# A change to a kernel

A Trainium2 kernel in raw Bass. Each change is traced through the code before it is run; then its result is given, and at the end why.

## The inputs

From the reference program:

~~~python
kernel_name = 'mk_decoder_preln_d1_seqx_r8_245d09'
~~~

The reference program's inputs, by name, type and shape:

~~~text
x: float32 [8, 256, 128]
ctx_1024: float32 [8, 512, 128]
mask_Bx1xSxS2_bf1: bool [8, 1, 256, 512]
L0_attn_Wq: float32 [128, 128]
L0_attn_Wk: float32 [128, 128]
L0_attn_Wv: float32 [128, 128]
L0_attn_Wo: float32 [128, 128]
L0_xattn_Wq: float32 [128, 128]
L0_xattn_bq: float32 [128]
L0_xattn_Wk: float32 [128, 128]
L0_xattn_bk: float32 [128]
L0_xattn_Wv: float32 [128, 128]
L0_xattn_bv: float32 [128]
L0_xattn_Wo: float32 [128, 128]
L0_xattn_bo: float32 [128]
L0_ffn_keys: float32 [16, 128]
L0_ffn_w1: float32 [16, 512, 128]
L0_ffn_b1: float32 [16, 512]
L0_ffn_w2: float32 [16, 128, 512]
L0_ffn_b2: float32 [16, 128]
L0_ffn_rw: float32 [16, 128]
L0_ffn_rb: float32 [16]
~~~

## The kernel

This version passes the check below. Parts that the changes do not touch are left out, as marked.

~~~python
from contextlib import ExitStack
import numpy as np
import concourse.bass as bass
from concourse import mybir
F32 = mybir.dt.float32
F32R = mybir.dt.float32r
BF16 = mybir.dt.bfloat16
U8 = mybir.dt.uint8
ALU = mybir.AluOpType
ACT = mybir.ActivationFunctionType
AX = mybir.AxisListType.X
P = 128
B, N, D = 8, 256, 128
M = 512
H, HD = 16, 8
TN, TM = N // P, M // P
NT = B * TN
R, G = 4, H // 4
GP = G // 2
E, TOPK, FF = 16, 4, 512
FC = FF // P
EPS = 1e-5
BIG = float(2.0 ** 100)
DENOM_MIN = 1e-6
SCALE = 1.0 / float(np.sqrt(HD))
WEIGHTS = ("wqT_s", "wkT_s", "wvT_s", "woT_s")
WEIGHTS_X = ("wqT_x", "wkT_x", "wvT_x", "woT_x", "bq_x", "bk_x", "bv_x", "bo_x")
def wait(eng, sem, value, apart=None):
    if not isinstance(value, int) or value > 0:
        eng.wait_ge(sem, value)
        if apart is not None:
            eng.sem_inc(apart, 1)
class Chain:
    def __init__(self, eng, sem, apart=None):
        self.apart = apart
        self.eng, self.sem, self.base, self.n, self.loop0, self.per = eng, sem, 0, 0, None, None
# ... lines 37 to 47 left out
        self.base, self.n, self.per = b * per + self.loop0, 0, per
    def leave(self, b):
        assert self.n == self.per, (self.n, self.per)
        self.base, self.n = (b + 1) * self.per + self.loop0, 0
    def end(self, batches):
        self.base, self.n, self.loop0 = self.loop0 + batches * self.per, 0, None
def decoder_block(nc, a, out):
    with ExitStack() as ctx:
        def sb(name, shape, dt=F32):
            return ctx.enter_context(nc.sbuf_tensor(name, shape, dt))
        def sem(name):
            return ctx.enter_context(nc.semaphore(name))
        X = sb("X", [P, NT, D])
        ident = sb("ident", [P, P])
        ident_bf = sb("ident_bf", [P, P], BF16)
        ident_r = sb("ident_r", [P, P], F32R)
        halves = sb("halves", [P, 2])
        sel = sb("sel", [P, R * 9])
# ... lines 66 to 72 left out
        OnT = sb("OnT", [P, N])
        OT = sb("OT", [P, 2, N])
        HIq = sb("HIq", [P, NT, D], F32R)
        LOq = sb("LOq", [P, NT, D])
        def arena(phase):
            top = ctx.enter_context(ExitStack())
            return top, lambda name, shape, dt=F32: top.enter_context(
                nc.sbuf_tensor(f"{phase}_{name}", [P] + list(shape), dt))
        def ps(name, shape):
            return ctx.enter_context(nc.psum_tensor(name, [P] + shape, F32))
        slot = [ps(f"slot{i}", [2, 512]) for i in range(2)]
        tps = [ps(f"tps{i}", [512]) for i in range(2)]
        ops = ps("ops", [2, N])
        bps = ps("bps", [512])
        apart_g, apart_a, apart_s, apart_v = sem("apart_g"), sem("apart_a"), sem("apart_s"), sem("apart_v")
# ... lines 88 to 101 left out
        b_full, b_used, s_done = sem("b_full"), sem("b_used"), sem("s_done")
# ... lines 103 to 127 left out
        def ln_copy(act, xnT, k):
            for q in range(4):
                act.wait_ge(xt_full, 4 * k + q + 1)
                act.copy(xnT[:, 512 * q:512 * q + 512], slot[q // 2][:, q % 2, :]).then_inc(xt_rdy, 1)
# ... lines 132 to 134 left out
        at = [0]
# ... lines 136 to 156 left out
        UQ, UK = sS("UQ", [TN, H, 32], F32R), sS("UK", [TN, H, 32], F32R)
# ... lines 158 to 163 left out
        S_ITEMS = ("UK01", "UK23", "UQ01", "GQ", "GK01", "GK23", "UQ23")
        STI = len(S_ITEMS)
        topS.close()
        topX, sX = arena("X")
        XNx = sX("XN", [NT, D])
        xnTx = sX("xnT", [NT * P])
        QX = sX("QX", [NT, D])
        wq_x, wkv_x, wo_x = sX("wq", [D]), sX("wkv", [2 * D]), sX("wo", [D])
        bq_x, bkv_x, bo_x = sX("bq", [D]), sX("bkv", [2 * D]), sX("bo", [D])
        CT = sX("CT", [2, TM, D])
# ... lines 174 to 198 stand in the diff
        kw, ksq, lc = sF("kw", [E]), sF("ksq", [E]), sF("lc", [E])
        ones = sF("ones", [P])
        iota_i, iota_f = sF("iota_i", [E], mybir.dt.int32), sF("iota_f", [E])
        LG, EX, PICK, EQ = (sF(n, [NT, E]) for n in ("LG", "EX", "PICK", "EQ"))
        TOP, TOPI, TOPF = sF("TOP", [NT, 8]), sF("TOPI", [NT, 8], mybir.dt.uint32), sF("TOPF", [NT, 8])
        SM, RS = sF("SM", [NT]), sF("RS", [NT])
        WT, WTT = sF("WT", [NT, E]), sF("WTT", [512])
# ... lines 206 to 214 left out
        wtt_full, wtt_rdy, bo_full, bo_used = sem("wtt_full"), sem("wtt_rdy"), sem("bo_full"), sem("bo_used")
        ew_in, ew2_in = ([sem(f"{n}_in{i}") for i in range(2)] for n in ("ew", "ew2"))
# ... lines 217 to 267 stand in the diff
            x_t = a["x"].rearrange("b (t p) d -> p (b t) d", p=P)
            for q in range(4):
                sp.dma_start(X[:, 4 * q:4 * q + 4, :], x_t[:, 4 * q:4 * q + 4, :]).then_inc(x_in, 16)
            for j, n in enumerate(WEIGHTS[:3]):
                sp.dma_start(wqkv[:, j * D:(j + 1) * D], a[n]).then_inc(w_in, 16)
            sp.dma_start(wo_s[:, :], a["woT_s"]).then_inc(w_in, 16)
            sp.wait_ge(o_full, GP * (B - 1))
            sp.dma_start(wq_x[:, :], a["wqT_x"]).then_inc(wx_in, 16)
            sp.dma_start(wkv_x[:, 0:D], a["wkT_x"]).then_inc(wx_in, 16)
            sp.dma_start(wkv_x[:, D:2 * D], a["wvT_x"]).then_inc(wx_in, 16)
            sp.dma_start(wo_x[:, :], a["woT_x"]).then_inc(wx_in, 16)
            for dst, n in ((bq_x[:, :], "bq_x"), (bkv_x[:, 0:D], "bk_x"), (bkv_x[:, D:2 * D], "bv_x"),
                           (bo_x[:, :], "bo_x")):
                sp.dma_start(dst, a[n].partition_broadcast(P)).then_inc(wx_in, 16)
            ctx_t = a["ctx"].rearrange("b (t p) d -> b p t d", p=P)
            m_t = a["mask"].rearrange("b (t p) m -> b p t m", p=P)
            mT_t = a["maskT"].rearrange("b (t p) q -> b p t q", p=P)
# ... lines 285 to 308 stand in the diff
            w2_t = a["w2T"].rearrange("e (c p) d -> e p c d", p=P)
            def load_expert(e, p):
                wait(sp, y_full, (e - 1) * TB, apart_s)
                sp.dma_start(W1[:, p], a["w1T"][e]).then_inc(ew_in[p], 16)
                sp.dma_start(W2[:, p], w2_t[e]).then_inc(ew2_in[p], 16)
# ... lines 314 to 334 left out
        def _(g):
# ... lines 336 to 338 left out
            ch.link(g.affine_select(out=ident[:, :], in_=ident[:, :], compare_op=ALU.not_equal, fill=1.0,
                                    base=0, pattern=[[-1, P]], channel_multiplier=1))
# ... lines 341 to 379 left out
            def body(b, p, with_front, with_back, with_end):
                for h in range(H):
                    if with_front and h == 4:
                        query_tiles(b + 1)
                    if with_front and h == 12:
                        if not (isinstance(b, int) and b + 2 >= B):
                            key_tiles(b + 2)
                        value_tiles(b + 1, 1 - p)
                    g.wait_ge(root_rdy, b * H + h + 1)
                    g.tensor_tensor(Y[:, p, h], Y[:, p, h], Zr[:, h % ZR], ALU.add).then_inc(f_rdy, 1)
# ... lines 390 to 394 left out
            g.wait_ge(b_used, 3 * B + 1)
# ... lines 396 to 398 left out
            ch.step(g.memset(KF[:].bitcast(F32)[:, :, :, 24:26], 1.0))
            for p in range(2):
                ch.step(g.memset(VX[:, p, :, :, 8:9], 1.0))
            ch.sync()
            g.sem_inc(x_const, 1)
# ... lines 404 to 409 stand in the diff
                        g.tensor_copy(QF[:, tt, hs, f:f + 8],
# ... lines 411 to 440 stand in the diff
            g.sem_inc(rt_const, 1)
        @block.scalar
        def _(act):
            act.wait_ge(cst, 1)
            ln_scalar(act, 0)
            ln_copy(act, xnT, 0)
            for t in range(0, NT, 2):
                act.wait_ge(qkv_full, t + 1)
                act.copy(QKV[:, t, :], tps[0][:, 0:3 * D]).then_inc(qkv_even, 1)
# ... lines 450 to 457 left out
            def masked(dst, src, sem):
                for v in range(2):
                    ins = act.activation(dst[:, v], src, ACT.Copy, scale=halves[:, v:v + 1])
                ins.then_inc(sem, 1)
            def front_copy(b, p, n):
# ... lines 463 to 465 left out
                src = tps[n % 2]
# ... lines 467 to 480 left out
            def body(b, p, with_front, with_back, with_end):
# ... lines 482 to 496 left out
            def weights(b, p, half, between):
                act.preload_act_table_set("natural_log_exp_and_others")
                for j in range(2):
# ... lines 500 to 504 left out
                    act.wait_ge(ln_rdy, b * G + g + 1)
                    act.activation(v, v, ACT.Exp, scale=-1.0).then_inc(w_rdy, 1)
                    between(2 * j + 1)
            def out_copy(b, q):
                act.wait_ge(o_full, b * GP + q + 1)
                wait(act, b_full, b * 4 + 1 if q else b * 4 - 2)
                act.copy(OT[:, :, :], ops[:, :, :]).then_inc(o_rdy, 1)
            def back(b, p):
                weights(b, p, 1, lambda k: None)
# ... lines 514 to 555 stand in the diff
                act.wait_ge(xt_full, 8 + q + 1)
                act.copy(xnTf[:, cols], slot[q // 2][:, q % 2, :]).then_inc(xt_rdy, 1)
                act.copy(xTh[:, cols], slot[q // 2][:, q % 2, :]).then_inc(xt_high, 1)
            act.wait_ge(ex_in, 1)
            act.activation(EX[:], EX[:], ACT.Exp).then_inc(ex_rdy, 1)
# ... lines 561 to 583 left out
        def _(pe):
# ... lines 585 to 595 left out
            def front_item(b, p, n):
# ... lines 597 to 601 left out
                dst, what = tps[n % 2], S_ITEMS[n]
                if what[0] == "U":
                    src = UK if what[1] == "K" else UQ
# ... lines 605 to 620 left out
            def scores(b, p, h):
                g, r, v = h // R, h % R // 2 * 64, h % 2
                rg, vg = h // 8 * 64, h // R % 2
                if h in (0, 2, 8):
                    pe.wait_ge(s_tused, b * STI + STI - {0: 2, 2: 1, 8: 0}[h])
                wait(pe, u_used, b * H + h - 1)
                for kt in range(TN):
                    pe.matmul(slot[h % 2][:, 0, kt * N:(kt + 1) * N], UKT[r:r + 64, p, g, kt * P:(kt + 1) * P],
                              UQT[r:r + 64, v, g, :], start=True, stop=True)
                for kt in range(TN):
                    ins = pe.matmul(slot[h % 2][:, 1, kt * N:(kt + 1) * N],
                                    GKT[rg:rg + 64, p, h % 4, kt * P:(kt + 1) * P], GQT[rg:rg + 64, p, vg, :],
                                    start=True, stop=True)
                ins.then_inc(u_full, 1)
            def product(b, p, j):
# ... lines 636 to 649 left out
            def turn(b, q):
                if q == 0:
                    pe.wait_ge(b_used, b * 3 + 1)
                pe.wait_ge(o_rdy, b * GP + q + 1)
                for g in (0, 1):
                    for tt in range(TN):
                        ins = pe.matmul(bps[:, tt * 144 + (2 * q + g) * 36:tt * 144 + (2 * q + g + 1) * 36],
                                        OT[:, g, tt * P:(tt + 1) * P], sel[:, :], start=True, stop=True)
                ins.then_inc(b_full, 1)
            def back_at(b, p, k):
                product(b, p, k)
                if k == 5:
                    turn(b, 0)
            def end_at(b, k):
                if k == 0:
                    turn(b, 1)
                if k == 1:
                    pe.wait_ge(b_used, b * 3 + 2)
                    for tt in range(TN):
                        ins = pe.transpose(bps[:, tt * P:(tt + 1) * P], On[:, tt, :], ident[:, :])
                    ins.then_inc(b_full, 1)
                if k == 2:
                    pe.wait_ge(b_used, b * 3 + 3)
                    for tt in range(TN):
                        ins = pe.matmul(bps[:, tt * P:(tt + 1) * P], OnT[:, tt * P:(tt + 1) * P], wo_s[:, :],
                                        start=True, stop=True)
                    ins.then_inc(b_full, 1)
            def body(b, p, with_front, with_back, with_end):
                for h in range(H):
                    scores(b, p, h)
                    if h < 2:
                        front_item(b, p, STI - 2 + h)
                    if with_end and h in END_AT:
                        end_at(b - 2, END_AT.index(h))
                    for k, at in enumerate(BACK_AT):
                        if with_back and h == at:
                            back_at(b - 1, 1 - p, k)
                    if with_front:
                        for n in range(STI - 2):
                            if h == FRONT_AT[n]:
                                front_item(b + 1, 1 - p, n)
            def back(b, p):
                for k in range(3):
                    end_at(b - 1, k)
                for k in range(2 * G):
                    back_at(b, p, k)
# ... lines 696 to 727 stand in the diff
                    for j in range(2):
                        for t in range(TN):
# ... lines 730 to 814 stand in the diff
                for t in range(4):
                    ins = pe.matmul(tps[q % 2][:, t * P:(t + 1) * P], xnTx[:, (4 * q + t) * P:(4 * q + t + 1) * P],
# ... lines 817 to 834 stand in the diff
            pe.matmul(bps[:, 0:E], ones[:, :], ksq[:, :], start=True, stop=True).then_inc(ks_full, 1)
            logits = ops[:, :, :].rearrange("p a n -> p (a n)")
            for t in range(NT):
                pe.wait_ge(xt_rdy, 8 + t // 4 + 1)
                ins = pe.matmul(logits[:, t * E:(t + 1) * E], xnTf[:, t * P:(t + 1) * P], kw[:, :], start=True, stop=True)
# ... lines 840 to 854 left out
            def hidden(i, j):
# ... lines 856 to 860 left out
                cols = slice(tb * 512, (tb + 1) * 512)
# ... lines 862 to 902 left out
        def _(dve):
# ... lines 904 to 908 left out
            Q, K = (QKV[:, :, j * D:(j + 1) * D] for j in range(2))
# ... lines 910 to 948 left out
            def back_at(b, k):
# ... lines 950 to 982 left out
            def body(b, p, with_front, with_back, with_end):
                for h in range(H):
# ... lines 985 to 996 left out
                    if with_end and h in (3, 7, 11):
                        back_at(b - 2, (h - 3) // 4)
            def back(b, p):
                for e in (b - 1, b):
                    for k in range(3):
                        back_at(e, k)
            norm_features(0)
            factor(0, 0)
# ... lines 1005 to 1093 stand in the diff
                dve.tensor_tensor(QX[:, 4 * q:4 * q + 4, :], tps[q % 2][:, :].rearrange("p (t d) -> p t d", d=D),
                                  bq_x[:, :].unsqueeze(1).broadcast_to([P, 4, D]), ALU.add).then_inc(qx_used, 1)
            dve.wait_ge(qx_used, 4)
            dve.wait_ge(xn_rdy, 2 * NT)
            ch.link(dve.tensor_copy(HIq[:], QX[:]))
            ch.step(dve.tensor_tensor(LOq[:], QX[:], HIq[:].bitcast(F32), ALU.subtract))
            ch.step(dve.tensor_tensor(X[:], X[:], bo_x[:, :].unsqueeze(1).broadcast_to([P, NT, D]), ALU.add))
# ... lines 1101 to 1125 stand in the diff
                dve.wait_ge(ew_in[p], i * 16 + 16)
                wait(dve, y_full, (e - 1) * TB)
                dve.tensor_copy(W1h[:, p], W1[:, p]).then_inc(w1_high, 1)
                dve.wait_ge(w1_high, e + 1)
                dve.tensor_tensor(W1l[:, p], W1[:, p], W1h[:, p].bitcast(F32), ALU.subtract).then_inc(w1_parts, 1)
# ... lines 1131 to 1135 left out
            for q in range(4):
                cols = slice(512 * q, 512 * q + 512)
# ... lines 1138 to 1158 left out
            for j in range(TOPK):
                dst = EQ if j else PICK
# ... lines 1161 to 1175 left out
            def add(e, k, tb, prior):
# ... lines 1177 to 1225 left out
~~~

## The check

Each version is built for the chip and then run in the instruction-level simulator with its race detector on. The run must end, and the outputs must be finite and agree with the reference within bounds. A version can fail by a data race, a semaphore race, a deadlock, NaN or inf, wrong values, a read of memory that it has not written, or a refusal by the build. The simulator fills memory that was never written with NaN and refuses most reads of bytes that still belong to an earlier tile.

## Change 1, to the kernel above

~~~diff
--- before.py
+++ after.py
@@ -174,25 +174,27 @@
         ctxT = sX("ctxT", [M])
         KV = sX("KV", [TM, D])
         QF, KF = sX("QF", [TN, H, 32], F32R), sX("KF", [TM, H, 32], F32R)
-        QFT, QFT2 = sX("QFT", [2, G, N], F32R), sX("QFT2", [2, G, N], F32R)
+        QFT, QFT2 = sX("QFT", [G, N], F32R), sX("QFT2", [G, N], F32R)
         KFT = sX("KFT", [2, G, M], F32R)
         VX = sX("VX", [2, TM, H, 32])
         M8, MT8 = sX("M8", [2, TN, M], U8), sX("MT8", [2, TM, N], U8)
         MB, MBT = sX("MB", [2, TN, M], BF16), sX("MBT", [2, TM, N], BF16)
         MX = sX("MX", [TN, H])
-        W = sX("W", [4, TM, N])
+        WR = 8
+        W = sX("W", [WR, TM, N])
+        OTX = sX("OT", [2, 2, N])
         VST = sX("VST", [TM, D])
         junk = sX("junk", [TN, M], BF16)
         topX.close()
         qx_full, qx_used, q_prep = sem("qx_full"), sem("qx_used"), sem("q_prep")
         wx_in, x_const = sem("wx_in"), sem("x_const")
         c_in, m_in, mt_in = ([sem(f"{n}_in{i}") for i in range(2)] for n in ("c", "m", "mt"))
-        x_tfull, x_tact, x_tdve = sem("x_tfull"), sem("x_tact"), sem("x_tdve")
+        t_full, t_act, t_dve = sem("t_full"), sem("t_act"), sem("t_dve")
         k_rdy, kf_rdy, qf_rdy, q2_rdy = sem("k_rdy"), sem("kf_rdy"), sem("qf_rdy"), sem("q2_rdy")
         qmax_rdy, rec_rdy = sem("qmax_rdy"), sem("rec_rdy")
         mb_rdy, mbt_rdy, vx_rdy = sem("mb_rdy"), sem("mbt_rdy"), sem("vx_rdy")
         mx_full, mx_rdy, e_full, e_rdy = sem("mx_full"), sem("mx_rdy"), sem("e_full"), sem("e_rdy")
-        pv_head, xo_rdy, xb_full, xb_used = sem("pv_head"), sem("xo_rdy"), sem("xb_full"), sem("xb_used")
+        pv_done, xo_rdy = sem("pv_done"), sem("xo_rdy")
         topF, sF = arena("F")
         XNf, xnTf = sF("XN", [NT, D]), sF("xnT", [NT * P])
         keysT, rwT, rb_b = sF("keysT", [E]), sF("rwT", [E]), sF("rb", [E])
@@ -217,51 +219,36 @@
         w1_parts, w1_high, xt_high, xt_parts = sem("w1_parts"), sem("w1_high"), sem("xt_high"), sem("xt_parts")
         h_full, h_rdy, y_full, y_used = sem("h_full"), sem("h_rdy"), sem("y_full"), sem("y_used")
         out_done = sem("out_done")
-        X_FIRST = [(n, 0) for n in range(9)] + [(0, 1), (1, 1), (2, 1), (9, 0), (3, 1), (4, 1), (7, 1), (5, 1)]
-        X_FIRST_AT = (0, 2, 4, 9, 10, 11, 13, 14)
-        X_BODY = ((10, 0, 1), (6, 1, 2), (0, 2, 3), (1, 2, 5), (8, 1, 6), (2, 2, 7), (9, 1, 10),
-                  (3, 2, 12), (4, 2, 13), (7, 2, 14), (5, 2, 15))
-        XI = len(X_BODY)
-        def by(items):
-            d = sum(it[0] in (1, 2) for it in items)
-            return len(items) - d, d
-        def x_before(b):
-            return X_FIRST + [(n, c + i) for i in range(b) for n, c, _ in X_BODY if c + i < B]
-        (X_A0, X_D0), (XA, XD) = by(X_FIRST), by(X_BODY)
-        def x_acts(b):
-            return by(x_before(b))[0] if isinstance(b, int) else b * XA + X_A0
-        class XItem:
-            def __init__(self, i, b=None, p=0):
-                if b is None:
-                    (self.n, self.c), before, base = X_FIRST[i], X_FIRST[:i], (0, 0, 0)
-                elif isinstance(b, int):
-                    self.n, self.c = X_BODY[i][0], b + X_BODY[i][1]
-                    before = x_before(b) + [x for x in X_BODY[:i] if x[1] + b < B]
-                    base = (0, 0, 0)
-                else:
-                    self.n, self.c = X_BODY[i][0], b + X_BODY[i][1]
-                    before = X_FIRST + list(X_BODY) * p + list(X_BODY[:i])
-                    base = tuple((b - p) * x for x in (XI, XA, XD))
-                self.p = self.c % 2 if b is None else (p + X_BODY[i][1]) % 2
-                self.bank = tps[len(before) % 2]
-                last, (acts, dves) = before[-2:], by(before)
-                self.k, self.act = base[0] + len(before), base[1] + acts
-                if len(last) < 2:
-                    self.bank_free = (x_tact, 0)
-                elif last[0][0] in (1, 2):
-                    self.bank_free = (x_tdve, base[2] + dves - (last[1][0] in (1, 2)))
-                else:
-                    self.bank_free = (x_tact, base[1] + acts - (last[1][0] not in (1, 2)))
-        def x_items(b, h, nxt, nxt2):
-            return [i for i, (n, c, at) in enumerate(X_BODY) if at == h and (c == 0 or (nxt, nxt2)[c - 1])]
-        def x_batches(eng, body):
-            body(0, 0, True, True)
-            with eng.Fori(0, 2) as i:
-                for k in (1, 2):
-                    body(i * 2 + k, k % 2, True, True)
-            body(B - 3, 1, True, True)
-            body(B - 2, 0, True, False)
-            body(B - 1, 1, False, False)
+        HS = H
+        E_BANKS = (slot[0], slot[1])
+        BANKS = {"t": bps[:, :], "m0": tps[0][:, :], "m1": tps[1][:, :], "e0": slot[0][:, 0, :],
+                 "e1": slot[0][:, 1, :], "e2": slot[1][:, 0, :], "e3": slot[1][:, 1, :]}
+        T_FIRST = ((("ctx", 0), "m0"), (("kv0", 0), "m1"), (("kv1", 0), "m0"))
+        ROUND = ("e0", "e1", "e2", "e3", "t")
+        T_NEXT = tuple((x, ROUND[i % 5]) for i, x in enumerate(
+            (("k0", 0), ("q0", 0), ("k1", 0), ("k2", 0), ("q1", 0), ("k3", 0), ("ctx", 1), ("kv0", 1), ("kv1", 1),
+             ("k0", 1), ("k1", 1), ("s0", 0), ("k2", 1), ("q0", 1))))
+        T_NEXT_AT = (-1, -1, -1, -1, -1, 0, 0, 1, 3, 6, 7, 9, 11, 13)
+        T_LOOP = (("s1", 0, 0), ("k3", 1, 1), ("ctx", 2, 2), ("turn", -1, 3), ("kv0", 2, 4), ("q1", 1, 5),
+                  ("tr", -1, 6), ("kv1", 2, 7), ("proj", -1, 8), ("s0", 1, 10), ("k0", 2, 11), ("k1", 2, 12),
+                  ("q0", 2, 13), ("k2", 2, 14))
+        T_TAIL = ("turn", "tr", "proj")
+        ON_DVE = ("kv0", "kv1", "turn", "tr", "proj")
+        def t_loop(b):
+            return [((n, b + d), hs) for n, d, hs in T_LOOP if 0 <= b + d < B]
+        T_ORDER = (list(T_FIRST) + list(T_NEXT) + [(x, "t") for b in range(B) for x, _ in t_loop(b)]
+                   + [((n, B - 1), "t") for n in T_TAIL])
+        T_AT = {x: i for i, (x, _) in enumerate(T_ORDER)}
+        def t_count(i):
+            on_dve = T_ORDER[i][0][0] in ON_DVE
+            return (t_dve if on_dve else t_act), sum((x[0] in ON_DVE) == on_dve for x, _ in T_ORDER[:i + 1])
+        def t_emptied(*x):
+            return t_count(T_AT[x])
+        def t_bank(*x):
+            return BANKS[T_ORDER[T_AT[x]][1]]
+        def t_before(*x):
+            same = [i for i in range(T_AT[x]) if T_ORDER[i][1] == T_ORDER[T_AT[x]][1]]
+            return t_count(same[-1]) if same else (t_act, 0)
         block = ctx.enter_context(nc.Block())
         @block.sync
         def _(sp):
@@ -285,24 +272,16 @@
             for c in range(2):
                 sp.dma_start(CT[:, c], ctx_t[c]).then_inc(c_in[c], 16)
             sp.wait_ge(b_used, 3 * B + 1)
-            def load(c, p):
-                if isinstance(c, int):
-                    done = {0: 0, 1: 0, 2: 1, 3: X_FIRST.index((0, 1)) + 1}[c]
-                else:
-                    done = c * XI + (len(X_FIRST) + 3 - 4 * XI)
-                if not (isinstance(c, int) and c < 2):
-                    wait(sp, x_tfull, done, apart_s)
+            for c in range(B):
+                p = c % 2
+                if c >= 2:
+                    sp.wait_ge(t_full, T_AT["ctx", c - 2] + 1)
                     sp.dma_start(CT[:, p], ctx_t[c]).then_inc(c_in[p], 16)
-                wait(sp, mb_rdy, c - 1, apart_s)
+                wait(sp, mb_rdy, c - 1)
                 sp.dma_start(M8[:, p], m_t[c]).then_inc(m_in[p], 16)
-                wait(sp, mbt_rdy, c - 1, apart_s)
+                wait(sp, mbt_rdy, c - 1)
                 sp.dma_start(MT8[:, p], mT_t[c]).then_inc(mt_in[p], 16)
-            for c in range(4):
-                load(c, c % 2)
-            with sp.Fori(2, B // 2) as i:
-                for p in range(2):
-                    load(i * 2 + p, p)
-            sp.wait_ge(xb_used, 3 * B)
+            sp.wait_ge(*t_emptied("proj", B - 1))
             for dst, src in ((keysT[:, :], a["keysT"]), (rwT[:, :], a["rwT"]), (rb_b[:, :], a["rb"].partition_broadcast(P)),
                              (B1[:], a["b1"]), (b2_sb[0:E, :], a["b2"])):
                 sp.dma_start(dst, src).then_inc(rw_in, 16)
@@ -404,6 +383,8 @@
             def heads(x):
                 return x.rearrange("p t (h d) -> p t h d", d=HD)
             def q_features(c, half):
+                if c:
+                    g.wait_ge(t_full, T_AT[("s0", "s1")[half], c - 1] + 1)
                 cols, hs = slice(64 * half, 64 * half + 64), slice(8 * half, 8 * half + 8)
                 for tt in range(TN):
                     for f, src in ((0, HQ), (8, HQ), (16, LOq)):
@@ -411,30 +392,27 @@
                                       src[:, bass.ts(c, TN)][:, tt, cols].rearrange("p (h d) -> p h d", d=HD)
                                       ).then_inc(qf_rdy, 1)
             def k_features(c):
-                wait(g, k_rdy, c * 2 + 2, apart_g)
+                if c:
+                    g.wait_ge(t_full, T_AT["k3", c - 1] + 1)
+                g.wait_ge(k_rdy, c * 2 + 2)
                 g.tensor_copy(KF[:, :, :, 0:8], heads(KV[:, :, :])).then_inc(kf_rdy, 1)
-                wait(g, kf_rdy, c * 3 + 1, apart_g)
+                g.wait_ge(kf_rdy, c * 3 + 1)
                 g.tensor_copy(KF[:, :, :, 16:24], KF[:, :, :, 0:8]).then_inc(kf_rdy, 1)
-                g.tensor_tensor(KF[:, :, :, 8:16], heads(KV[:, :, :]), KF[:].bitcast(F32)[:, :, :, 0:8], ALU.subtract).then_inc(kf_rdy, 1)
+                g.tensor_tensor(KF[:, :, :, 8:16], heads(KV[:, :, :]), KF[:].bitcast(F32)[:, :, :, 0:8],
+                                ALU.subtract).then_inc(kf_rdy, 1)
             k_features(0)
             g.wait_ge(q_prep, 1)
             q_features(0, 0)
             q_features(0, 1)
-            g.wait_ge(x_tfull, X_FIRST.index((6, 0)) + 1)
             k_features(1)
-            g.wait_ge(x_tfull, X_FIRST.index((9, 0)) + 1)
             q_features(1, 0)
-            def body(b, p, nxt, nxt2):
-                if nxt:
-                    wait(g, x_tfull, XItem(0, b).k + 1, apart_g)
+            for b in range(B):
+                if b + 1 < B:
                     q_features(b + 1, 1)
-                if nxt2:
-                    wait(g, x_tfull, XItem(1, b).k + 1, apart_g)
+                if b + 2 < B:
                     k_features(b + 2)
-                    wait(g, x_tfull, XItem(6, b).k + 1, apart_g)
                     q_features(b + 2, 0)
-            x_batches(g, body)
-            g.wait_ge(xb_used, 3 * B)
+            g.wait_ge(*t_emptied("proj", B - 1))
             ch.step(g.memset(ones[:, :], 1.0))
             ch.link(g.iota(iota_i[:, :], pattern=[[1, E]], base=0, channel_multiplier=0))
             ch.link(g.tensor_copy(iota_f[:, :], iota_i[:, :]))
@@ -514,42 +492,49 @@
                 for q in range(GP):
                     out_copy(b, q)
             batches(act, front, body, back)
-            def copy_item(it):
-                n, p, src = it.n, it.p, it.bank[:, :]
-                wait(act, x_tfull, it.k + 1, apart_a)
-                if n < 7:
-                    act.copy(ctxT[:, :] if n == 0 else KFT[:, p, n - 3, :], src).then_inc(x_tact, 1)
+            def t_copy(n, c):
+                src = t_bank(n, c)
+                act.wait_ge(t_full, T_AT[n, c] + 1)
+                if n == "ctx":
+                    ins = act.copy(ctxT[:, :], src)
+                elif n[0] == "k":
+                    ins = act.copy(KFT[:, c % 2, int(n[1]), :], src)
                 else:
-                    g = (n - 7) % 2 * 2
-                    masked((QFT if n < 9 else QFT2)[:, :, g:g + 2, :], src.rearrange("p (g n) -> p g n", g=2), x_tact)
-            def out_copy(b, q):
-                wait(act, pv_head, b * H + 8 * (q + 1), apart_a)
-                wait(act, xb_full, b * 4 + 1 if q else b * 4 - 2, apart_a)
-                act.copy(OT[:, :, :], ops[:, :, :]).then_inc(xo_rdy, 1)
-            def body(b, p, nxt, nxt2):
-                for h in range(H):
-                    for j in range(2):
-                        k = (b * H + h) * 2 + j
-                        wait(act, e_full, k + 1, apart_a)
-                        if not (isinstance(b, int) and b == 0 and h < 4):
-                            wait(act, pv_head, b * H + h - 3, apart_a)
-                        act.activation(W[:, h % 4, 2 * j:2 * j + 2, :].rearrange("p t n -> p (t n)"), slot[0][:, j, :],
-                                       ACT.Exp, scale=SCALE).then_inc(e_rdy, 1)
-                    if h == 0 and not (isinstance(b, int) and b == 0):
-                        out_copy(b - 1, 1)
-                    if h == 8:
-                        out_copy(b, 0)
-                    for i in x_items(b, h, nxt, nxt2):
-                        if X_BODY[i][0] not in (1, 2):
-                            copy_item(XItem(i, b, p))
+                    half = 2 * int(n[1])
+                    dst = QFT if n[0] == "q" else QFT2
+                    ins = act.copy(dst[:, half:half + 2, :], src.rearrange("p (g n) -> p g n", g=2))
+                ins.then_inc(t_act, 1)
+            def weights_x(b, hs):
+                u, j = hs // 2, hs % 2
+                k = b * HS + hs
+                act.wait_ge(e_full, 2 * (k + 1))
+                wait(act, pv_done, R * (b * G + u // 2 - 1))
+                at = 2 * u % WR
+                act.activation(W[:, at:at + 2, 2 * j:2 * j + 2, :].rearrange("p h t n -> p h (t n)"),
+                               E_BANKS[k % 2][:, :, :], ACT.Exp, scale=SCALE).then_inc(e_rdy, 1)
+            def out_copy_x(b, q):
+                act.wait_ge(pv_done, R * (b * G + 2 * q + 2))
+                if b and q == 0:
+                    act.wait_ge(t_full, T_AT["turn", b - 1] + 1)
+                act.copy(OTX[:, q, :, :], ops[:, :, :]).then_inc(xo_rdy, 1)
             ln_scalar(act, 1)
-            for i, (n, c) in enumerate(X_FIRST):
-                if i == 3:
-                    ln_copy(act, xnTx, 1)
-                if n not in (1, 2):
-                    copy_item(XItem(i))
-            x_batches(act, body)
-            out_copy(B - 1, 1)
+            t_copy("ctx", 0)
+            ln_copy(act, xnTx, 1)
+            for (n, c), _ in T_NEXT:
+                if n not in ON_DVE:
+                    t_copy(n, c)
+            for b in range(B):
+                here = t_loop(b)
+                for hs in range(HS):
+                    weights_x(b, hs)
+                    if b and hs == 1:
+                        out_copy_x(b - 1, 1)
+                    if hs == 9:
+                        out_copy_x(b, 0)
+                    for (n, c), at in here:
+                        if at == hs and n not in ON_DVE:
+                            t_copy(n, c)
+            out_copy_x(B - 1, 1)
             ln_scalar(act, 2)
             for q in range(4):
                 cols = slice(512 * q, 512 * q + 512)
@@ -696,32 +681,28 @@
                 for k in range(3):
                     end_at(b, k)
             batches(pe, front, body, back)
-            def data_count(c, p, once):
-                return 16 * once * (c // 2 + 1) if isinstance(c, int) else c * (8 * once) + 8 * once * (2 - p)
-            def item(it):
-                n, p, c, dst = it.n, it.p, it.c, it.bank
-                wait(pe, *it.bank_free)
-                if n == 0:
-                    pe.wait_ge(c_in[p], data_count(c, p, 1))
+            def item(n, c):
+                p, dst = c % 2, t_bank(n, c)
+                wait(pe, *t_before(n, c))
+                if n == "ctx":
+                    pe.wait_ge(c_in[p], 16 * (c // 2 + 1))
                     for t in range(TM):
                         ins = pe.transpose(dst[:, t * P:(t + 1) * P], CT[:, p, t, :], ident[:, :])
-                elif n < 3:
-                    if n == 1:
-                        wait(pe, x_tact, it.act)
+                elif n in ("kv0", "kv1"):
+                    pe.wait_ge(*t_emptied("ctx", c))
                     for j in range(2):
-                        t = (n - 1) * 2 + j
+                        t = int(n[2]) * 2 + j
                         ins = pe.matmul(dst[:, j * N:(j + 1) * N], ctxT[:, t * P:(t + 1) * P], wkv_x[:, :],
                                         start=True, stop=True)
-                elif n < 7:
-                    if n == 3:
-                        pe.wait_ge(kf_rdy, c * 3 + 3)
+                elif n[0] == "k":
+                    g = int(n[1])
+                    pe.wait_ge(kf_rdy, c * 3 + 3)
                     for t in range(TM):
                         ins = pe.transpose(dst.bitcast(F32R)[:, t * P:(t + 1) * P],
-                                           KF[:, t, R * (n - 3):R * (n - 2), :].rearrange("p h f -> p (h f)"),
-                                           ident_r[:, :])
-                else:
-                    half = (n - 7) % 2
-                    if n < 9:
+                                           KF[:, t, R * g:R * (g + 1), :].rearrange("p h f -> p (h f)"), ident_r[:, :])
+                elif n in ("q0", "q1", "s0", "s1"):
+                    half = int(n[1])
+                    if n[0] == "q":
                         pe.wait_ge(qf_rdy, (c * 2 + half + 1) * 6)
                     else:
                         pe.wait_ge(q2_rdy, c * 2 + half + 1)
@@ -730,85 +711,72 @@
                             ins = pe.transpose(dst.bitcast(F32R)[:, j * N + t * P:j * N + (t + 1) * P],
                                                QF[:, t, R * (half * 2 + j):R * (half * 2 + j + 1), :]
                                                .rearrange("p h f -> p (h f)"), ident_r[:, :])
-                ins.then_inc(x_tfull, 1)
-            def maxima(c, p, h, t):
-                g, r, v = h // R, slice(h % R // 2 * 64, h % R // 2 * 64 + 64), h % 2
-                k = (c * H + h) * 2 + t
-                if not (isinstance(c, int) and c == 0 and h == 0):
-                    pe.wait_ge(mx_rdy, k - 1)
-                pe.matmul(slot[1][:, t, :], QFT[r, v, g, t * P:(t + 1) * P], KFT[r, p, g, :],
-                          start=True, stop=True).then_inc(mx_full, 1)
-            def scores(b, p, h, j):
-                g, r, v = h // R, slice(h % R // 2 * 64, h % R // 2 * 64 + 64), h % 2
-                if not (isinstance(b, int) and b == 0 and h == 0):
-                    pe.wait_ge(e_rdy, (b * H + h - 1) * 2 + j + 1)
-                for t in (2 * j, 2 * j + 1):
-                    cols = slice(t % 2 * N, (t % 2 + 1) * N)
-                    pe.matmul(slot[0][:, j, cols], KFT[r, p, g, t * P:(t + 1) * P], QFT2[r, v, g, :],
-                              start=True, stop=False)
-                    ins = pe.matmul(slot[0][:, j, cols], ident_bf[:, :], MBT[:, p, t, :], start=False, stop=True)
-                ins.then_inc(e_full, 1)
-            def product(b, p, h):
-                pe.wait_ge(e_rdy, (b * H + h + 1) * 2)
-                if h == 0:
-                    pe.wait_ge(vx_rdy, b + 1)
-                if h % 8 == 0:
-                    wait(pe, xo_rdy, b * GP + h // 8)
-                r, half = slice(32 * (h % R), 32 * (h % R) + 32), h // R % 2
-                for t in range(TM):
-                    ins = pe.matmul(ops[r, half, :], VX[:, p, t, h, :], W[:, h % 4, t, :],
-                                    start=(t == 0), stop=(t == TM - 1))
-                ins.then_inc(pv_head, 1)
-            def turn(b, q):
-                if q == 0:
-                    wait(pe, xb_used, b * 3)
-                pe.wait_ge(xo_rdy, b * GP + q + 1)
-                for g in (0, 1):
-                    for tt in range(TN):
-                        ins = pe.matmul(bps[:, tt * 144 + (2 * q + g) * 36:tt * 144 + (2 * q + g + 1) * 36],
-                                        OT[:, g, tt * P:(tt + 1) * P], sel[:, :], start=True, stop=True)
-                ins.then_inc(xb_full, 1)
-            def end_at(b, k):
-                if k == 0:
-                    turn(b, 1)
-                if k == 1:
-                    pe.wait_ge(xb_used, b * 3 + 1)
+                elif n == "turn":
+                    pe.wait_ge(xo_rdy, (c + 1) * 2)
+                    for q in range(2):
+                        for g in range(2):
+                            for tt in range(TN):
+                                at = tt * 144 + (2 * q + g) * 36
+                                ins = pe.matmul(bps[:, at:at + 36], OTX[:, q, g, tt * P:(tt + 1) * P], sel[:, :],
+                                                start=True, stop=True)
+                elif n == "tr":
                     for tt in range(TN):
                         ins = pe.transpose(bps[:, tt * P:(tt + 1) * P], On[:, tt, :], ident[:, :])
-                    ins.then_inc(xb_full, 1)
-                if k == 2:
-                    pe.wait_ge(xb_used, b * 3 + 2)
+                else:
                     for tt in range(TN):
                         ins = pe.matmul(bps[:, tt * P:(tt + 1) * P], OnT[:, tt * P:(tt + 1) * P], wo_x[:, :],
                                         start=True, stop=True)
-                    ins.then_inc(xb_full, 1)
-            def body(b, p, nxt, nxt2):
-                first = isinstance(b, int) and b == 0
-                for h in range(H):
-                    if h == 0:
-                        pe.wait_ge(x_tact, x_acts(b))
-                        pe.wait_ge(mbt_rdy, b + 1)
-                    if h == 8:
-                        pe.wait_ge(x_tact, x_acts(b) + (4 if nxt2 else 3 if nxt else 1))
-                    for j in range(2):
-                        scores(b, p, h, j)
-                        if nxt:
-                            maxima(b + 1, 1 - p, h, j)
-                    if h:
-                        product(b, p, h - 1)
-                    elif not first:
-                        product(b - 1, 1 - p, H - 1)
-                    if h == 11:
-                        turn(b, 0)
-                    if not first and h in (2, 5, 9):
-                        end_at(b - 1, (2, 5, 9).index(h))
-                    for i in x_items(b, h, nxt, nxt2):
-                        item(XItem(i, b, p))
+                ins.then_inc(t_full, 1)
+            def maxima(c, h, t):
+                g, r = h // R, slice(32 * (h % R), 32 * (h % R) + 24)
+                k = (c * H + h) * 2 + t
+                wait(pe, mx_rdy, k - 1)
+                if t == 0 and h % R == 0:
+                    pe.wait_ge(*t_emptied(f"k{g}", c))
+                    if g % 2 == 0:
+                        pe.wait_ge(*t_emptied(f"q{g // 2}", c))
+                pe.matmul(tps[t][:, :], QFT[r, g, t * P:(t + 1) * P], KFT[r, c % 2, g, :],
+                          start=True, stop=True).then_inc(mx_full, 1)
+            def scores_x(b, hs):
+                u, j = hs // 2, hs % 2
+                k, g, p = b * HS + hs, u // 2, b % 2
+                E = E_BANKS[k % 2]
+                if hs == 0:
+                    pe.wait_ge(mbt_rdy, b + 1)
+                if hs % 8 == 0:
+                    pe.wait_ge(*t_emptied(f"s{hs // 8}", b))
+                wait(pe, e_rdy, k - 1)
+                for i in range(2):
+                    pe.matmul(E[:, i, :], ident_bf[:, :], MBT[:, p, 2 * j:2 * j + 2, :].rearrange("p t n -> p (t n)"),
+                              start=True, stop=False)
+                for tt in range(2):
+                    t = 2 * j + tt
+                    for i in range(2):
+                        r = 32 * ((2 * u + i) % R)
+                        ins = pe.matmul(E[:, i, tt * N:(tt + 1) * N], KFT[r:r + 32, p, g, t * P:(t + 1) * P],
+                                        QFT2[r:r + 32, g, :], start=False, stop=(tt == 1))
+                        if tt == 1:
+                            ins.then_inc(e_full, 1)
+            def product_x(b, g, half):
+                k = b * G + g
+                pe.wait_ge(e_rdy, 4 * k + 3 + half)
+                if half == 0:
+                    if g == 0:
+                        pe.wait_ge(vx_rdy, b + 1)
+                    if g % 2 == 0:
+                        wait(pe, xo_rdy, b * 2 + g // 2)
+                for t in (2 * half, 2 * half + 1):
+                    for r in range(R):
+                        h = R * g + r
+                        ins = pe.matmul(ops[32 * r:32 * r + 32, g % 2, :], VX[:, b % 2, t, h, :],
+                                        W[:, h % WR, t, :], start=(t == 0), stop=(t == TM - 1))
+                        if t == TM - 1:
+                            ins.then_inc(pv_done, 1)
             pe.wait_ge(wx_in, 16 * 8)
-            for i in range(3):
-                item(XItem(i))
+            for (n, c), _ in T_FIRST:
+                item(n, c)
             ln_tensor(pe, XNx, 1)
-            pe.wait_ge(x_tdve, 2)
+            pe.wait_ge(*t_emptied("kv1", 0))
             for q in range(4):
                 pe.wait_ge(xt_rdy, 4 + q + 1)
                 wait(pe, qx_used, q - 1)
@@ -817,18 +785,34 @@
                                     wq_x[:, :], start=True, stop=True)
                 ins.then_inc(qx_full, 1)
             pe.wait_ge(qx_used, 4)
-            for i in range(3, 9):
-                item(XItem(i))
-            pe.wait_ge(x_tact, 7)
-            for h in range(H):
-                for t in range(TN):
-                    maxima(0, 0, h, t)
-                if h in X_FIRST_AT:
-                    item(XItem(9 + X_FIRST_AT.index(h)))
-            x_batches(pe, body)
-            product(B - 1, 1, H - 1)
-            for k in range(3):
-                end_at(B - 1, k)
+            for hs in range(-1, HS):
+                if hs >= 0:
+                    for t in range(TN):
+                        maxima(0, hs, t)
+                for ((n, c), _), at in zip(T_NEXT, T_NEXT_AT):
+                    if at == hs:
+                        item(n, c)
+            for bank in ROUND[:4]:
+                pe.wait_ge(*t_count(max(i for i, x in enumerate(T_NEXT) if x[1] == bank) + len(T_FIRST)))
+            for b in range(B):
+                here = t_loop(b)
+                for hs in range(HS):
+                    scores_x(b, hs)
+                    if b + 1 < B:
+                        for t in range(TN):
+                            maxima(b + 1, hs, t)
+                    if hs >= 4:
+                        if hs % 4 < 2:
+                            product_x(b, hs // 4 - 1, hs % 4)
+                    elif b and hs < 2:
+                        product_x(b - 1, G - 1, hs)
+                    for (n, c), at in here:
+                        if at == hs:
+                            item(n, c)
+            for half in range(2):
+                product_x(B - 1, G - 1, half)
+            for n in T_TAIL:
+                item(n, B - 1)
             ln_tensor(pe, XNf, 2)
             pe.wait_ge(kw_rdy, 2)
             pe.wait_ge(rt_const, 1)
@@ -1005,89 +989,67 @@
             batches(dve, lambda b, p: None, body, back)
             ch.end(B)
             dve.wait_ge(b_used, 3 * B + 1)
-            def keys_values(it):
-                n, c = it.n - 1, it.c
-                wait(dve, x_tfull, it.k + 1)
+            def keys_values(name, c):
+                n = int(name[2])
+                dve.wait_ge(t_full, T_AT[name, c] + 1)
                 if n == 0:
                     wait(dve, kf_rdy, c * 3)
                     wait(dve, vx_rdy, c)
-                src = it.bank[:, :].rearrange("p (t c) -> p t c", c=2 * D)
+                src = t_bank(name, c).rearrange("p (t c) -> p t c", c=2 * D)
                 dve.tensor_tensor(KV[:, 2 * n:2 * n + 2, :], src[:, :, 0:D],
                                   bkv_x[:, 0:D].unsqueeze(1).broadcast_to([P, 2, D]), ALU.add).then_inc(k_rdy, 1)
                 dve.tensor_tensor(VST[:, 2 * n:2 * n + 2, :], src[:, :, D:2 * D],
-                                  bkv_x[:, D:2 * D].unsqueeze(1).broadcast_to([P, 2, D]), ALU.add).then_inc(x_tdve, 1)
-            def dcount(c, p):
-                return 16 * (c // 2 + 1) if isinstance(c, int) else c * 8 + 8 * (2 - p)
-            def mask_q(c, p):
-                dve.wait_ge(m_in[p], dcount(c, p))
-                dve.tensor_scalar(MB[:, p], M8[:, p], 1.0, BIG, ALU.subtract, ALU.mult).then_inc(mb_rdy, 1)
-            def mask_k(c, p):
-                dve.wait_ge(mt_in[p], dcount(c, p))
-                dve.tensor_scalar(MBT[:, p], MT8[:, p], 1.0, BIG, ALU.subtract, ALU.mult).then_inc(mbt_rdy, 1)
-            def maximum(c, p, h, t):
+                                  bkv_x[:, D:2 * D].unsqueeze(1).broadcast_to([P, 2, D]), ALU.add).then_inc(t_dve, 1)
+            def mask_q(c):
+                dve.wait_ge(m_in[c % 2], 16 * (c // 2 + 1))
+                dve.tensor_scalar(MB[:, c % 2], M8[:, c % 2], 1.0, BIG, ALU.subtract, ALU.mult).then_inc(mb_rdy, 1)
+            def mask_k(c):
+                dve.wait_ge(mt_in[c % 2], 16 * (c // 2 + 1))
+                if c >= 2:
+                    dve.wait_ge(e_full, 2 * HS * (c - 1))
+                dve.tensor_scalar(MBT[:, c % 2], MT8[:, c % 2], 1.0, BIG, ALU.subtract, ALU.mult).then_inc(mbt_rdy, 1)
+            def maximum(c, h, t):
                 k = (c * H + h) * 2 + t
-                if not (isinstance(c, int) and c == 0 and h == 0):
-                    dve.wait_ge(mx_rdy, k - 1)
+                wait(dve, mx_rdy, k - 1)
                 if h == 0 and t == 0:
                     dve.wait_ge(mb_rdy, c + 1)
-                wait(dve, mx_full, k + 1, None if isinstance(k, int) else apart_v)
-                dve.tensor_tensor_reduce(out=junk[:, t, :], in0=slot[1][:, t, :], in1=MB[:, p, t, :], scale=1.0,
+                dve.wait_ge(mx_full, k + 1)
+                dve.tensor_tensor_reduce(out=junk[:, t, :], in0=tps[t][:, :], in1=MB[:, c % 2, t, :], scale=1.0,
                                          scalar=-3.0e38, op0=ALU.add, op1=ALU.max,
                                          accum_out=MX[:, t, h:h + 1]).then_inc(mx_rdy, 1)
             def shift(c, half):
                 hs = slice(8 * half, 8 * half + 8)
                 dve.wait_ge(mx_rdy, c * (2 * H) + H * (half + 1))
+                dve.wait_ge(t_full, T_AT[("q0", "q1")[half], c] + 1)
                 dve.tensor_scalar(QF[:, :, hs, 24], MX[:, :, hs], -1.0, None,
                                   ALU.mult).then_inc(qmax_rdy, 1)
                 dve.wait_ge(qmax_rdy, c * 2 + half + 1)
                 dve.scalar_tensor_tensor(out=QF[:, :, hs, 25], in0=MX[:, :, hs], scalar=-1.0, in1=QF[:].bitcast(F32)[:, :, hs, 24],
                                          op0=ALU.mult, op1=ALU.subtract).then_inc(q2_rdy, 1)
-            def back_at(b, k):
-                if k == 0:
-                    dve.wait_ge(xb_full, b * 4 + 2)
+            def values(c):
+                wait(dve, pv_done, R * G * (c - 1))
+                dve.wait_ge(*t_emptied("kv1", c))
+                dve.tensor_copy(VX[:, c % 2, :, :, 0:8],
+                                VST[:].rearrange("p t (h d) -> p t h d", d=HD)).then_inc(vx_rdy, 1)
+            def back_at(n, b):
+                dve.wait_ge(t_full, T_AT[n, b] + 1)
+                if n == "turn":
                     o = bps[:, 0:2 * 144].rearrange("p (a n) -> p a n", n=9)
                     dve.reciprocal(rec[:].rearrange("p t h -> p (t h)"), o[:, :, 8]).then_inc(rec_rdy, 1)
                     dve.wait_ge(rec_rdy, b + 1)
                     dve.tensor_tensor(On[:].rearrange("p t (h d) -> p (t h) d", d=HD), o[:, :, 0:8],
                                       rec[:].rearrange("p t h -> p (t h)").unsqueeze(2).broadcast_to([P, TN * H, HD]),
-                                      ALU.mult).then_inc(xb_used, 1)
-                elif k == 1:
-                    dve.wait_ge(xb_full, b * 4 + 3)
-                    dve.tensor_copy(OnT[:, :], bps[:, 0:N]).then_inc(xb_used, 1)
+                                      ALU.mult).then_inc(t_dve, 1)
+                elif n == "tr":
+                    dve.tensor_copy(OnT[:, :], bps[:, 0:N]).then_inc(t_dve, 1)
                 else:
-                    dve.wait_ge(xb_full, b * 4 + 4)
                     xb = X[:, bass.ts(b, TN), :]
                     dve.tensor_tensor(xb, bps[:, 0:N].rearrange("p (t d) -> p t d", t=TN), xb,
-                                      ALU.add).then_inc(xb_used, 1)
-            def body(b, p, nxt, nxt2):
-                first = isinstance(b, int) and b == 0
-                if nxt:
-                    if not first:
-                        dve.wait_ge(pv_head, b * H)
-                    dve.wait_ge(x_tdve, b * XD + X_D0)
-                    dve.tensor_copy(VX[:, 1 - p, :, :, 0:8],
-                                    VST[:].rearrange("p t (h d) -> p t h d", d=HD)).then_inc(vx_rdy, 1)
-                for h in range(H):
-                    if nxt:
-                        for t in range(TN):
-                            maximum(b + 1, 1 - p, h, t)
-                        if h == 2:
-                            mask_k(b + 1, 1 - p)
-                        if h == 7:
-                            shift(b + 1, 0)
-                        if h == H - 1:
-                            shift(b + 1, 1)
-                    for i, (n, c, at) in enumerate(X_BODY):
-                        if n in (1, 2) and nxt2 and at + 1 == h:
-                            keys_values(XItem(i, b, p))
-                    if nxt2 and h == 12:
-                        mask_q(b + 2, p)
-                    if not first and h in (3, 6, 10):
-                        back_at(b - 1, (3, 6, 10).index(h))
+                                      ALU.add).then_inc(t_dve, 1)
             def first_keys_values():
                 dve.wait_ge(wx_in, 16 * 8)
-                keys_values(XItem(1))
-                keys_values(XItem(2))
+                keys_values("kv0", 0)
+                keys_values("kv1", 0)
             ln_vector(dve, ch, XNx, 1, first_keys_values)
             for q in range(4):
                 dve.wait_ge(qx_full, q + 1)
@@ -1101,25 +1063,42 @@
             ch.sync()
             dve.sem_inc(q_prep, 1)
             dve.wait_ge(x_const, 1)
-            dve.wait_ge(x_tdve, 2)
-            dve.tensor_copy(VX[:, 0, :, :, 0:8], VST[:].rearrange("p t (h d) -> p t h d", d=HD)).then_inc(vx_rdy, 1)
-            mask_q(0, 0)
+            values(0)
+            mask_q(0)
             for h in range(H):
                 for t in range(TN):
-                    maximum(0, 0, h, t)
+                    maximum(0, h, t)
                 if h == 7:
                     shift(0, 0)
-                if h in (3, 5):
-                    keys_values(XItem(10 + h // 5))
+                if h in (2, 4):
+                    keys_values(("kv0", "kv1")[h // 4], 1)
                 if h == 10:
-                    mask_k(0, 0)
+                    mask_k(0)
                 if h == 12:
-                    mask_q(1, 1)
+                    mask_q(1)
             shift(0, 1)
-            x_batches(dve, body)
-            for k in range(3):
-                back_at(B - 1, k)
-            dve.wait_ge(xb_used, 3 * B)
+            for b in range(B):
+                here = t_loop(b)
+                for hs in range(HS):
+                    if b + 1 < B:
+                        for t in range(TN):
+                            maximum(b + 1, hs, t)
+                        if hs == 2:
+                            values(b + 1)
+                        if hs == 3:
+                            mask_k(b + 1)
+                        if hs in (7, 15):
+                            shift(b + 1, hs // 8)
+                    if b + 2 < B and hs == 12:
+                        mask_q(b + 2)
+                    for (n, c), at in here:
+                        if at == hs and n in ("kv0", "kv1"):
+                            keys_values(n, c)
+                        elif at == hs and n in T_TAIL:
+                            back_at(n, c)
+            for n in T_TAIL:
+                back_at(n, B - 1)
+            dve.wait_ge(*t_emptied("proj", B - 1))
             ln_vector(dve, ch, XNf, 2)
             def split(i, p):
                 e = i * 2 + p
~~~

### Trace

**Step 1. Hunks in order.**
- Arena X: `QFT`/`QFT2` lose a factor of 2, `W` goes from 4 to 8 head slots, `OTX` is new.
- Semaphores: `t_full`, `t_act`, `t_dve`, `pv_done` replace `x_t*`, `pv_head`, `xb_*`.
- Schedule: `XItem` is replaced by the tables `T_FIRST`, `T_NEXT`, `T_LOOP`, `T_TAIL`. Loops are unrolled in Python.
- Sync: loads wait on `t_full`, `mb_rdy`, `mbt_rdy`.
- GpSimd: `q_features` and `k_features` contain their own waits.
- Scalar: `t_copy`, `weights_x` (two heads at once), `out_copy_x`.
- Tensor: `item`, `maxima` on `tps`, `scores_x` on `slot`, `product_x` by halves.
- Vector: `maximum` reads `tps`; `values`, `mask_k`, `back_at` are rewaited.

**Step 2. Space.** `QFT` and `QFT2` go from 8 to 4 KiB each (-8), `W` from 16 to 32 KiB (+16), `OTX` adds 4 KiB: net +12 KiB per partition. The X arena sums to about 140 KiB: XN/xnT/QX 24, weights and biases 4, CT 4, ctxT 2, KV 2, QF 4, KF 8, QFT pair 8, KFT 16, VX 16, masks 12, W 32, OTX 4, VST 2, junk 2. Printed persistent tensors add about 29 KiB. Lines 66 to 72 are left out, so the total cannot be formed; about 39 KiB remains for them under 208 KiB.

**Step 3. Schedule tables.** `T_NEXT` has 14 entries and `T_NEXT_AT` 14, nondecreasing. `T_LOOP` positions rise from 0 to 14, so issue order equals `T_ORDER`. ACT and DVE walk the same order filtered by `ON_DVE`, so `t_count` matches their increments. Each of ctx, kv0, kv1, k0..k3, q0, q1, s0, s1 appears once for batches 0 to 7; for example k3 is in `T_NEXT` for 0 and in `T_LOOP` at b=c-1 after that. No `T_AT` key is missing.

**Step 4. Bank `bps`, and On/OnT.** `tr` waits only on the previous item of bank t, often `q1`, not `turn`. Could it read `On` early? In a middle batch the order is turn, kv0, q1, tr; `kv0` already waited for turn's `t_dve`, and that increment sits on the write of `On`. At b=6 kv0 is filtered out and q1 waits for turn; at b=7 tr waits for it directly. `proj` after `tr` closes likewise through kv1. The first use of `bps` (q1,0) has no wait, but PE has passed `pe.wait_ge(qx_used, 4)`, which DVE raises after `dve.wait_ge(b_used, 3 * B + 1)`.

**Step 5. Scores banks.** Step k uses `E_BANKS[k % 2]` after `e_rdy >= k-1`, so reader k-2 is done. For k=0,1 the loop over `ROUND[:4]` waits for the last `T_NEXT` copies (k1,1; s0,0; k2,1; q0,1). Each step raises `e_full` by 2 and `weights_x` waits 2*(k+1).

The identity matmul starts over 512 columns, setting all their bits; the KFT matmuls then add with `start=False`. The Trainium skill (PSUM) says `last_mm` has no observable effect on hardware, so on the chip `stop=False` on the first 256 columns loses nothing. A fully masked query row still has -2^100 against a +2^100 shift, giving 0 as in the reverse order.

**Step 6. Row tiles.** Operands now start at partitions 0, 32, 64, 96, with 24 or 32 rows. The Trainium skill's TensorE page lists these starts as legal. The skill's PSUM page also warns that different row tiles writing one bank at once collide. In `scores_x` head i always goes to bank i, so the two row tiles use different banks; the 128-row identity matmul overlaps every row group. In `maxima`, head h+1 returns to `tps[t]` only after `mx_rdy >= k-1`, meaning the previous matmul was written and read. No pair is exposed.

The 24 rows hold the features written at `f` = 0, 8, 16; the shift columns 24 and 25 are excluded, so stale shifts cannot enter the maximum.

**Step 7. W and products.** Group g uses slots (4g..4g+3)%8. `wait(act, pv_done, R * (b * G + u // 2 - 1))` covers group g-2. Half 0 needs steps 4g and 4g+2, hence `e_rdy >= 4k+3`; half 1 needs 4k+4. Both agree. Both halves of `ops` share one bank. A start for odd g clears the bits of even g, but that group has finished, and data stay. The four column tiles are in different quadrants. Overwriting `ops` waits for `xo_rdy` b*2+g//2.

**Step 8. Buffers halved.** `QFT[:, 0:2]` is overwritten by q0,b+2 at hs 13, after `maxima(b+1, 0..7)`; ACT waits for the later PE transpose, and matmuls complete in order. q1,b+1 at hs 5 follows the previous batch's heads 8..15. `QFT2`: s0,b+1 at hs 10 follows steps 0..7; s1,b at hs 0 follows the previous steps 8..15. `KFT`: k0, k1, k2 of b+2 at hs 11, 12, 14 follow groups finished at 3, 7, 11; k3 falls in the next batch.

**Step 9. Other reuse.** `q_features(c)` waits for s of c-1; `shift` waits for q of c, so columns 24 and 25 change after s of c-1 was read. `k_features` waits for k3,c-1. `values(c)` waits `pv_done` 16*(c-1), all products through c-2. `mask_k(c)` waits `e_full` 32*(c-1), all scores of c-2. `OTX` waits for turn of b-1. `CT`, `M8` and `MT8` reloads wait for reader c-2.

**Step 10. Cycles.** First trip: kv0,1 is issued at hs 1 and consumed by DVE at h 2; kv1,1 at 3 and 4; k_features(1) then feeds k0,1 at 6; shift(0,0) at 7 feeds s0,0 at 9; that frees q_features(1,0) for q0,1 at 13. Middle batch: product(b-1,3) ends at hs 1, out_copy at ACT hs 1, turn at 3; values at DVE 2 needs only that product. kv1,b+2 at 7, k_features, k0 at 11. s0 at 10, q_features, q0 at 13. s1,b at hs 0 needs shift at DVE hs 15 of the previous batch. Last: product(7,3), out_copy, turn, tr, proj. No cycle appears.

**Step 11. Names.** `X_OT` differs from `OT`. Loop variable `at` becomes local to the engine functions, while `at = [0]` stands outside; its uses are left out, so no failure can be drawn. Phase F writers wait for `proj` of batch 7.

**Step 12. Weighing.** No printed line leads to a fault. The riskiest access is the 32-row score matmul pair beside shared banks, closed by head i owning bank `E[:, i]` and `wait(pe, e_rdy, k - 1)`. The remaining doubt is left-out space and names. The version is expected to pass.

Verdict before the run: it passes the check (chance of passing: 77 in 100).

### Result

The version passed the check. It also gave the right result on a Trainium2 chip.

## Why change 1 passed

A near version failed with a data race:

~~~text
PsumBankConflict: PSUM bank conflict (core 0): DVE READ(bps) and the earlier PE WRITE(bps) both use PSUM bank 7, partitions 0-31, and nothing orders them: the earlier instruction is PE instruction #1108 and engine DVE is only synchronized with PE instructions through #1104.
Prior Instruction I-3648 :  PE Matmult out=[dt.float32@bps_set+384:[[512, 128], [1, 128]]] in=[dt.float32@ident_set:[[128, 128], [1, 128]], dt.float32@X_CT_set+384:[[1024, 128], [1, 128]]] start_tensor_calc=True stop_tensor_calc=True is_transpose=True tile_size=(128, 128) tile_position=(0, 0)  update:S[t_full]++1
[cut]
~~~

From that version to this one:

~~~diff
--- before.py
+++ after.py
@@ -224,5 +224,5 @@
         BANKS = {"t": bps[:, :], "m0": tps[0][:, :], "m1": tps[1][:, :], "e0": slot[0][:, 0, :],
                  "e1": slot[0][:, 1, :], "e2": slot[1][:, 0, :], "e3": slot[1][:, 1, :]}
-        T_FIRST = ((("ctx", 0), "t"), (("kv0", 0), "m0"), (("kv1", 0), "m1"))
+        T_FIRST = ((("ctx", 0), "m0"), (("kv0", 0), "m1"), (("kv1", 0), "m0"))
         ROUND = ("e0", "e1", "e2", "e3", "t")
         T_NEXT = tuple((x, ROUND[i % 5]) for i, x in enumerate(
@@ -755,5 +755,5 @@
                         r = 32 * ((2 * u + i) % R)
                         ins = pe.matmul(E[:, i, tt * N:(tt + 1) * N], KFT[r:r + 32, p, g, t * P:(t + 1) * P],
-                                        QFT2[r:r + 32, g, :], start=False, stop=True)
+                                        QFT2[r:r + 32, g, :], start=False, stop=(tt == 1))
                         if tt == 1:
                             ins.then_inc(e_full, 1)
~~~

The easiest break is the handover of `bps` from self-attention to the new `t` bank. The first item on a bank gets `(t_act, 0)` from `t_before`, so `wait(pe, *t_before(n, c))` waits for nothing. The passing table begins `(("ctx", 0), "m0")`, so the first user of `bps` is `("q1", 0)`. PE reaches it only after `pe.wait_ge(qx_used, 4)`, and DVE raises `qx_used` after `dve.wait_ge(b_used, 3 * B + 1)`, hence after its last self-attention read. Bank `m0` is free: `scores` in the last self-attention batch waits at `h == 8` on `s_tused` for all 7 front items.

The near version began `(("ctx", 0), "t")`. PE could then transpose `X_CT_set` into `bps` right after the last output projection. The message names that write, the fourth transpose (`bps_set+384`, PE #1108), and a DVE read ordered only through PE #1104. The DVE instruction is not named; likely it is the last self-attention read of `bps`, and #1104 the last projection matmul.

The rule comes from the message and the Trainium skill's PSUM page: two engines on one bank and quadrant must be ordered.

The trace in hindsight. The forecast was right. Step 4 decided it: it saw that the first use of `bps` has no wait of its own and closed it with `pe.wait_ge(qx_used, 4)` and `b_used`. The near version's race is that same handover without that wait in front.

One small slip, step 10: "values at DVE 2 needs only that product". `values` also has `dve.wait_ge(*t_emptied("kv1", c))`; DVE emptied that item in an earlier batch, so no cycle follows.

The recounted sums, schedule positions and semaphore values hold. The steps did not ask who last read `tps` and `slot` before their first new use; `s_tused` and `xt_rdy` close those. The pass settles the doubts of steps 2 and 11, which rested on left-out lines.

To carry over. When a table assigns work to PSUM banks across a phase change, check for each bank's first item, which has no predecessor in the table, which wait orders it after the last reader of the previous phase.
